# A change to a kernel

A Trainium2 kernel in raw Bass. Each change is traced through the code before it is run; then its result is given, and at the end why.

## The inputs

From the reference program:

~~~python
kernel_name = 'mk_audio_tower_d1_tok_audfeat512_r4_466a31'
~~~

The reference program's inputs, by name, type and shape:

~~~text
x: float32 [8, 750, 128]
L0_tok_W1: float32 [128, 512]
L0_tok_b1: float32 [512]
L0_tok_W2: float32 [512, 512]
L0_tok_b2: float32 [512]
L0_tok_W3: float32 [512, 1]
L0_tok_b3: float32 [1]
L0_attn_norm_w: float32 [1, 1, 128]
L0_attn_w_qkv: float32 [128, 1536]
L0_attn_mem_kv: float32 [2, 8, 64, 8]
L0_attn_w_out: float32 [512, 128]
L0_attn_b_out: float32 [128]
L0_attn_out_norm_w: float32 [1, 1, 128]
L0_ffn_switch_w: float32 [16, 128]
L0_ffn_switch_b: float32 [16]
L0_ffn_expert_w: float32 [16, 128, 128]
L0_ffn_expert_b: float32 [16, 128]
~~~

## The kernel

This version passes the check below. Parts that the changes do not touch are left out, as marked.

~~~python
from contextlib import ExitStack
import numpy as np
import concourse.bass as bass
from concourse import mybir
F32 = mybir.dt.float32
F32R = mybir.dt.float32r
BF16 = mybir.dt.bfloat16
U32 = mybir.dt.uint32
I32 = mybir.dt.int32
ALU = mybir.AluOpType
ACT = mybir.ActivationFunctionType
AX = mybir.AxisListType
class Counted:
    def __init__(self, sem, per):
        self.sem, self.per = sem, per
    def count(self, b, k):
        return b * self.per + k
def after(eng, counted, b, k):
    eng.wait_ge(counted.sem, counted.count(b, k))
def audio_tower(nc, x, W1, b1, W2, b2, W3, b3, norm_w, w_qkv, mem_kv, w_out, b_out, out_norm_w,
                switch_w, switch_b, expert_w, expert_b, out):
    B, T, C = x.shape
    H = W1.shape[1]
    G = T // 2
    TP = 125
    TJ, GJ = T // TP, G // TP
# ... lines 27 to 29 left out
    HEADS, D = mem_kv.shape[1], mem_kv.shape[2]
# ... lines 31 to 33 left out
    NK = G + NM
    KEYS = [slice(a, min(a + 128, NK)) for a in range(0, NK, 128)]
    TOKS = [slice(a, min(a + 128, G)) for a in range(0, G, 128)]
    KJ = len(KEYS)
    MEM = G - TOKS[-1].start
    E = switch_w.shape[0]
    CAP = int(1.2 * B * G / E)
    SLOT_ROWS = B - 2
    N = SLOT_ROWS * G
    TS = 120
    ROOM = 2 * TS
    SLOTS = E * ROOM
    EPS = 1e-5
    ROOT_C = float(C) ** 0.5
# ... lines 48 to 53 stand in the diff
        def counted(name, per):
            return Counted(ctx.enter_context(nc.semaphore(name)), per)
        def sem(name):
            return ctx.enter_context(nc.semaphore(name))
        slot_x = nc.dram_tensor("slot_x", [SLOTS + N, C], F32, kind="Internal").ap()
        slot_y = nc.dram_tensor("slot_y", [SLOTS, C], F32, kind="Internal").ap()
        psA = [ctx.enter_context(nc.psum_tensor(f"psA{i}", [128, 512], F32)) for i in range(2)]
        psB = [ctx.enter_context(nc.psum_tensor(f"psB{i}", [128, 512], F32)) for i in range(2)]
        psC = [ctx.enter_context(nc.psum_tensor(f"psC{i}", [128, 512], F32)) for i in range(4)]
        ident = sb("ident", [128, 128])
        ones = sb("ones", [128, 128])
# ... lines 65 to 68 left out
        neg_g = sb("neg_g", [TP, G])
# ... lines 70 to 94 left out
        part32 = sb("part32", [64, TS], F32R)
        ebs = sb("ebs", [E, C])
        zero = eb_parts[0:TS].bitcast(F32).rearrange("p (e c) -> p e c", e=E)
# ... lines 98 to 113 left out
        A = sb("A", [TP, TJ, G])
# ... lines 115 to 120 left out
        xh = sb("xh", [C, G + 1], F32R); xl = sb("xl", [C, G + 1], F32R)
# ... lines 122 to 145 left out
        xfT = sb("xfT", [C, G])
# ... lines 147 to 166 left out
        sx_a = ewf[0:TS]
        sx_b = h2b[0:TS].rearrange("p k n -> p (k n)").rearrange("p (e c) -> p e c", e=E)
        ya = h1[0:TS].rearrange("p k i t -> p (k i t)")[:, 0:E * C].rearrange("p (e c) -> p e c", e=E)
        yb = A[0:TS].rearrange("p j g -> p (j g)")[:, 0:E * C].rearrange("p (e c) -> p e c", e=E)
# ... lines 171 to 181 left out
        last_only = [t[:, i * G:(i + 1) * G] for t in wide for i in range(t.shape[1] // G)][0:E]
        ring = [t[:].rearrange("p j c -> p (j c)")[:, i * G:(i + 1) * G] for t in (xt_all, xs_all, dx_all) for i in range(2)] + [b2_all[:, 0:G], W3_all[:, 0:G]]
        only = {PRIOR: [ring[e % RING] for e in range(E)], LAST: last_only}
        rmw = osq
        ohT = {PRIOR: neg_g[0:E, :], LAST: kT[0:E, 0, 0:G]}
# ... lines 187 to 213 left out
        c_ctx = counted("c_ctx", 1); c_cba = counted("c_cba", 1); c_cbd = counted("c_cbd", 1)
        c_m = counted("c_m", 1); c_rk = counted("c_rk", 1); c_ms = counted("c_ms", 1)
        c_fin = counted("c_fin", 1); c_o = counted("c_o", 1); c_ss = counted("c_ss", 3); c_rs2 = counted("c_rs2", 1); c_ro = counted("c_ro", 2)
        c_on = counted("c_on", 3); c_h2 = counted("c_h2", 1)
        c_bn2 = counted("c_bn2", 3); c_mv2 = counted("c_mv2", 1); c_var2 = counted("c_var2", 1); c_rs3 = counted("c_rs3", 1); c_xf = counted("c_xf", 1)
        c_xft = counted("c_xft", 1); c_xfc = counted("c_xfc", 1); c_lg = counted("c_lg", 1); c_lb = counted("c_lb", 1)
        c_mx = counted("c_mx", 1); c_eq = counted("c_eq", 2); c_rm = counted("c_rm", 1); c_oh = counted("c_oh", 1)
        c_ls = counted("c_ls", 1); c_le = counted("c_le", 1); c_sume = counted("c_sume", 1); c_rp = counted("c_rp", 1)
        c_cnt = counted("c_cnt", 4); c_pos = counted("c_pos", 1); c_pp = counted("c_pp", 2)
        c_keep = counted("c_keep", 1); c_idx = counted("c_idx", 9); c_sct = counted("c_sct", 48)
# ... lines 224 to 230 stand in the diff
        s_only = {b: sem(f"s_only{b}") for b in (PRIOR, LAST)}; s_dense = {b: sem(f"s_dense{b}") for b in (PRIOR, LAST)}
        ROW_ORDER = [PRIOR, 0, 1, 2, LAST, 3, 4, 5]
        block = ctx.enter_context(nc.Block())
        def bank_xf(b):
            return psC[2] if row_is(b, LAST) else psA[1]
        def bank_lg(b):
            if row_is(b, PRIOR):
# ... lines 238 to 244 stand in the diff
            return psC[2] if row_is(b, LAST) else psA[1]
        def xf_turned(b):
            return W1f[:, 0:G] if row_is(b, LAST) else xfT[:]
        def row_is(b, row):
            return isinstance(b, int) and b == row
        def ends(b):
            return row_is(b, LAST - 1) or row_is(b, LAST)
        def bank_warp(b):
            return psA[0] if row_is(b, LAST) else psC[2]
        def bank_xn(b):
            return psA[1] if row_is(b, LAST) else psC[1]
        def bank_vq(b, j):
            return psC[1] if row_is(b, LAST) and j == 2 else psC[(2 + j) % 4]
        def bank_v(b, j):
            return psC[(0, 2, 3)[j]] if row_is(b, LAST) else bank_vq(b, j)
        def bank_k(b, p):
            return psC[(0, 2, 3, 1)[p]] if row_is(b, LAST) else psC[(1 + p) % 4]
        def h2_slot(j):
            return j % 4
        def h2_before(j):
            return j + 4 if j < 2 else j
        def half_cols(j):
            c = (j % GJ) * TP
            return j // GJ, slice(c, c + TP)
        def before(b):
            return None if isinstance(b, int) and b == 0 else b - 1
        def has_next(m):
            return not isinstance(m, int) or m < LAST
        def pipeline(eng, step, ending, setup):
            def rows(i):
                return [b if 0 <= b < B else None for b in (i + 1, i, i - 1, i - 2)]
            step(*rows(-1))
            setup()
            for i in range(2):
                step(*rows(i))
            for i in range(2, B - 2):
                step(i + 1, i, i - 1, i - 2)
            step(*rows(B - 2))
            ending()
        @block.sync
        def _(sp):
            WIDE = TP // 16 * 16
            def load_tokens(b, prev):
                if prev is not None:
                    after(sp, c_xt, prev, 2)
                    after(sp, c_dx, prev, 1)
                for p in (slice(0, WIDE), slice(WIDE, TP)):
                    sp.dma_start(xt[p], x[bass.ds(b, 1)].rearrange("o (p j) c -> p (o j) c", j=TJ)[p]).then_inc(c_x.sem, 16)
            def load_next_tokens(b, prev):
                if prev is not None:
                    after(sp, c_dx, prev, 1)
                sp.dma_start(xs[0:TP - 1, 0, :],
                             x[bass.ds(b, 1)].rearrange("o (p j) c -> p (o j) c", j=TJ)[1:TP, 0, :]).then_inc(c_xs.sem, 16)
            load_tokens(0, None)
            sp.dma_start(W2f, W2.rearrange("(k p) n -> p k n", p=128)).then_inc(s_w2, 16)
            for dst, src in ((b2r, b2.partition_broadcast(TP)), (W3r, W3.rearrange("h o -> (o h)").partition_broadcast(TP))):
                sp.dma_start(dst, src).then_inc(s_w3, 16)
            sp.wait_ge(s_zero, 1)
# ... lines 303 to 305 left out
            for dst, src in ((b3r[:], b3.partition_broadcast(TP)),
# ... lines 307 to 314 left out
                sp.dma_start(dst, src, allow_slow_non_contiguous=True).then_inc(s_wr, 16)
            sp.wait_ge(s_zero, 2)
            for i in range(2):
                rows = SLOTS // 2
                sp.dma_start(slot_x[i * rows:(i + 1) * rows].rearrange("(p r) c -> p r c", p=TS), zero).then_inc(s_zfill, 16)
            for b in range(2, B):
                load_tokens(b, b - 1)
                load_next_tokens(b, b - 1)
                if b == 2:
                    sp.wait_ge(s_prepc, 6)
                    sp.dma_start(ewf[0:64].rearrange("p e c -> p (e c)"),
                                 expert_b.rearrange("e c -> (e c)").partition_broadcast(64)).then_inc(s_eb, 16)
            after(sp, c_sct, SLOT_ROWS - 1, 48)
            after(sp, c_z, LAST, TJ)
            sp.wait_ge(s_ebl, 2)
            for i in range(2):
                part = slot_x[i * 8 * ROOM:(i + 1) * 8 * ROOM].rearrange("(e s) c -> s e c", s=ROOM)
                sp.dma_start(sx_a[:, 8 * i:8 * i + 8, :], part[0:TS]).then_inc(s_sx[i], 16)
                sp.dma_start(sx_b[:, 8 * i:8 * i + 8, :], part[TS:ROOM]).then_inc(s_sx[i], 16)
            for i in range(4):
# ... lines 335 to 341 stand in the diff
                sp.dma_start(out[b].rearrange("(j p) c -> p j c", p=TP), yg[b]).then_inc(s_out, 16)
            sp.wait_ge(s_out, 16 * B)
        @block.gpsimd
        def _(pool):
            pool.memset(ident[:], 0.0).then_inc(s_csel, 1)
            pool.wait_ge(s_csel, 1)
            pool.affine_select(out=ident[:], in_=ident[:], compare_op=ALU.not_equal, fill=1.0, base=0,
                               pattern=[[-1, 128]], channel_multiplier=1).then_inc(s_ident, 1)
            pool.memset(xTh[:, :, HALF:HP].bitcast(F32), 0.0).then_inc(s_const, 1)
            pool.memset(xTl[:, :, HALF:HP].bitcast(F32), 0.0).then_inc(s_const, 1)
# ... lines 352 to 360 left out
            pool.iota(neg_g[:], pattern=[[-1, G]], base=0, channel_multiplier=0,
# ... lines 362 to 372 left out
            pool.memset(parts[:], 1.0 / G).then_inc(s_const, 1)
            pool.memset(cbd[:], 0.0).then_inc(s_const, 1)
            pool.memset(cnt[:], 0.0).then_inc(s_const, 1)
            pool.memset(xh[:, G:G + 1].bitcast(F32), 0.0).then_inc(s_const, 1)
            pool.memset(xl[:, G:G + 1].bitcast(F32), 0.0).then_inc(s_const, 1)
# ... lines 378 to 395 left out
            def norm2(b, prev):
                after(pool, c_ss, b, 3)
                if prev is not None:
                    after(pool, c_ro, prev, 1)
                pool.tensor_tensor(rs2[:, 0], ss[:], p_half, ALU.pow).then_inc(c_rs2.sem, 1)
# ... lines 401 to 414 left out
            def scatter(b, prev):
                pool.wait_ge(s_zfill, 32)
                after(pool, c_pp, b, 2)
# ... lines 418 to 434 left out
                pool.tensor_scalar(tok[:], tok[:], float(G), None, ALU.add).then_inc(c_idx.sem, 1)
# ... lines 436 to 441 left out
            def step(m, f, k, r):
                if f is not None:
                    sigmoid_pow(f, before(f))
                if r is not None:
                    scatter(r, before(r))
                if f is not None:
                    norm1(f, before(f))
                if k is not None:
                    norm2(k, before(k))
                if m is not None:
                    differences(m, before(m))
# ... lines 453 to 460 stand in the diff
            def ending():
                sigmoid_pow(LAST, PRIOR)
                scatter(PRIOR - 1, PRIOR - 2)
                norm1(LAST, PRIOR)
# ... lines 465 to 481 stand in the diff
            def copy(out_, in_):
                return nc.scalar.activation(out_, in_, ACT.Copy)
            def x_hi(b, prev, i):
                after(act, c_xt, b, i + 1)
                if prev is not None:
                    after(act, c_l1, prev, 8)
                copy(xTh[:, i, 0:HALF], psA[i][:, 0:HALF]).then_inc(c_xth.sem, 1)
            def gelu1(b, prev, i, k):
                n = i * HK + k
                after(act, c_l1, b, n + 1)
                if prev is not None and k == 0:
                    after(act, c_h1l, prev, i + 1)
                nc.scalar.activation(h1[:, k, i, :], psA[n % 2][:, 0:HP], ACT.Gelu, bias=b1c[:, k:k + 1]).then_inc(c_g1.sem, 1)
# ... lines 495 to 498 left out
            def take_h(b, prev):
# ... lines 500 to 503 left out
                copy(h[:].rearrange("p j c -> p (j c)"), bank_warp(b)[0:TP, 0:GJ * C]).then_inc(c_h.sem, 1)
            def xn_hi(b, prev):
# ... lines 506 to 508 left out
                copy(xh[:, 0:G], bank_xn(b)[:, 0:G]).then_inc(c_xh.sem, 1)
            def take_v(b, prev, j):
# ... lines 511 to 514 left out
                copy(v[0:n, j, :], bank_v(b, j)[0:n, :]).then_inc(c_vc.sem, 1)
# ... lines 516 to 525 left out
            def route_exp(b, prev):
                after(act, c_ls, b, 1)
                nc.scalar.activation(le[:].rearrange("p j e -> p (j e)"), le[:].rearrange("p j e -> p (j e)"),
                                     ACT.Exp).then_inc(c_le.sem, 1)
            def take_kt(b, prev, j):
# ... lines 531 to 534 left out
                copy(kT[0:n, j, :], psC[j][0:n, :]).then_inc(c_kta.sem, 1)
            def take_qt(b, prev, j):
                after(act, c_qt, b, j + 1)
                if prev is not None:
                    after(act, c_fin, prev, 1)
                copy(qT[:, j, :, :].rearrange("p a t -> p (a t)"), psC[j][:, 0:PAIRS * TP]).then_inc(c_qtc.sem, 1)
            def take_ctx(b, prev):
                after(act, c_ctx, b, 1)
                if prev is not None:
                    after(act, c_m, prev, 1)
                copy(cbd[D:128, :, D:128], psC[0][D:128, :].rearrange("p (a d) -> p a d", a=PAIRS)[:, :, D:128]).then_inc(c_cba.sem, 1)
                if ends(b):
                    copy(cbd[0:D, :, 0:D], psC[0][0:D, :].rearrange("p (a d) -> p a d", a=PAIRS)[:, :, 0:D]).then_inc(c_cbd.sem, 1)
            def take_xft(b, prev):
# ... lines 549 to 551 left out
                copy(xf_turned(b), bank_xf(b)[:, 0:G]).then_inc(c_xfc.sem, 1)
            def setup():
                act.wait_ge(s_prept, 1)
                copy(mvT[:], psC[0][0:NM, 0:HID]).then_inc(s_prepc, 1)
                act.wait_ge(s_prept, 2)
                copy(swT[:], psC[1][:, 0:E]).then_inc(s_prepc, 1)
                for i in range(4):
                    act.wait_ge(s_prept, 3 + i)
                    copy(ewT[:, 4 * i:4 * i + 4, :], psC[2 + i % 2][:].rearrange("p (e f) -> p e f", e=4)).then_inc(s_prepc, 1)
# ... lines 561 to 566 left out
            def upper_biases():
                act.wait_ge(s_eb, 16)
                act.wait_ge(s_zfill, 32)
                copy(eb_parts[0:64], ewf[0:64].rearrange("p e c -> p (e c)")).then_inc(s_ebh, 1)
            def take_tokens(p):
                act.wait_ge(s_ext, p + 1)
                if p == 0:
                    after(act, c_h1l, LAST, 2)
                if p >= 2:
                    act.wait_ge(s_ey, p - 1)
                copy(sxT[:, p % 2, :], psA[0][:, 0:2 * ROOM]).then_inc(s_exc, 1)
            def take_outputs(p):
                if p == 0:
                    after(act, c_h1l, LAST, 2)
                    after(act, c_warp, LAST, 1)
                act.wait_ge(s_ey, p + 1)
# ... lines 583 to 589 stand in the diff
                    gelu1(m, before(m), 0, 1)
                if f is not None:
                    gelu2(f, 5)
                if k is not None:
                    take_kt(k, before(k), 0)
                if m is not None:
                    gelu1(m, before(m), 0, 2)
                if k is not None:
                    take_kt(k, before(k), 1)
                if m is not None:
# ... lines 600 to 606 left out
                if k is not None:
                    for j in range(GJ):
                        take_qt(k, before(k), j)
                    take_ctx(k, before(k))
# ... lines 611 to 638 left out
                if k is not None:
                    route_exp(k, before(k))
                if m is not None:
                    gelu2(m, 4)
            def ending():
                f, k = LAST, PRIOR
# ... lines 645 to 648 left out
                take_ctx(k, before(k))
                for j in range(GJ):
                    take_qt(k, before(k), j)
# ... lines 652 to 658 left out
                take_outputs(0)
                take_tokens(2)
                key_exp(f, before(f), 0)
                take_xft(k, before(k))
                take_outputs(1)
                key_exp(f, before(f), 1)
                take_tokens(3)
                key_exp(f, before(f), 2)
                take_outputs(2)
                key_exp(f, before(f), 3)
                take_tokens(4)
# ... lines 670 to 688 stand in the diff
            act.dma_start(b1c[:], b1.rearrange("(k p) -> p k", p=128), allow_slow_non_contiguous=True).then_inc(s_b1, 16)
            for i in range(2):
                x_hi(0, None, i)
            act.wait_ge(s_b1, 16)
            pipeline(act, step, ending, setup)
        @block.tensor
        def _(pe):
            mm = nc.tensor.matmul
            def split(ps, wh, wl, mh, ml):
                mm(ps, wh, ml, start=True, stop=False)
                mm(ps, wl, mh, start=False, stop=False)
                return mm(ps, wh, mh, start=False, stop=True)
            def x_transposed(b, prev, i, k):
# ... lines 702 to 706 left out
                for j in range(GJ):
                    last = nc.tensor.transpose(psA[i][:, j * TP:(j + 1) * TP], xt[:, GJ * i + j, :], ident[0:TP, 0:TP])
                last.then_inc(c_xt.sem, 1)
            def layer1(b, prev, i, k):
# ... lines 711 to 717 left out
                split(psA[n % 2][:, 0:HP], W1h[:, w], W1l[:, w], xTh[:, i, :], xTl[:, i, :]).then_inc(c_l1.sem, 1)
            def layer2(b, prev, j):
# ... lines 720 to 727 left out
                ps = psB[j % 2][0:TP, :]
                for k in range(HK):
                    hi, lo = h1h[:, k, i, cols], h1l[:, k, i, cols]
                    mm(ps, lo, W2h[:, k, :], start=k == 0, stop=False)
                    mm(ps, hi, W2l[:, k, :], start=False, stop=False)
                    last = mm(ps, hi, W2h[:, k, :], start=False, stop=k == HK - 1)
                last.then_inc(c_l2.sem, 1)
            def sums(b, prev):
# ... lines 736 to 741 left out
                mm(psC[3][0:TP, 0:1], tri[:], pre[:, TJ - 1:TJ], start=True, stop=True)
                mm(psC[3][0:TP, 1:2], parts[:], pre[:, TJ - 1:TJ], start=True, stop=True).then_inc(c_cs.sem, 1)
            def warp(b, prev):
                after(pe, c_clip, b, 1)
                after(pe, c_dx, b, 1)
                if row_is(b, LAST):
# ... lines 748 to 756 left out
            def xn_transposed(b, prev):
                after(pe, c_xn, b, 1)
                if row_is(b, LAST):
                    after(pe, c_g1, b, 8)
                    after(pe, c_xfc, b - 2, 1)
                elif prev is not None:
                    after(pe, c_ms, prev, 1)
# ... lines 764 to 766 left out
            def values(b, prev, j):
# ... lines 768 to 770 left out
                if row_is(b, LAST):
# ... lines 772 to 779 left out
                ps = bank_v(b, j)[0:cols.stop - cols.start, :]
                split(ps, xh[:, cols], xl[:, cols], Wqh[:, w], Wql[:, w]).then_inc(c_v.sem, 1)
            def queries(b, prev, j):
                if not row_is(b, LAST):
# ... lines 784 to 789 left out
                else:
                    after(pe, c_ms, prev, 1)
                ps = bank_vq(b, j)[0:TP, :]
                cols, w = slice(j * TP, (j + 1) * TP), slice(0, HID)
                split(ps, xh[:, cols], xl[:, cols], Wqh[:, w], Wql[:, w]).then_inc(c_q.sem, 1)
            def keys(b, prev, p):
# ... lines 796 to 799 left out
                if row_is(b, LAST) and p == 0:
# ... lines 801 to 803 left out
                split(bank[:, 0:G + 1], Wqh[:, w], Wql[:, w], xh[:], xl[:])
                mm(bank[:, G:NK], ident[:], mkv[:, 0, p, :], start=True, stop=True).then_inc(c_k.sem, 1)
            def k_transposed(b, prev, j):
                after(pe, c_ke, b, 4)
                if row_is(b, LAST) and j != 1:
                    after(pe, c_vc, b, 1 if j == 0 else 2)
                if j == 1 and prev is not None and not row_is(b, LAST):
                    after(pe, c_pp, prev, 1)
                n = KEYS[j].stop - KEYS[j].start
                for p in range(PAIRS):
                    last = nc.tensor.transpose(psC[j][0:n, p * 128:(p + 1) * 128], ek[:, p, KEYS[j]], ident[:])
                last.then_inc(c_kt.sem, 1)
            def q_transposed(b, prev, j):
                after(pe, c_qn, b, 1)
                after(pe, c_kta, b, j + 1)
                if ends(b) and j == 0:
                    after(pe, c_cba, b, 1)
                    after(pe, c_cbd, b, 1)
                for p in range(PAIRS):
                    last = nc.tensor.transpose(psC[j][:, p * TP:(p + 1) * TP], q[:, j, p * 128:(p + 1) * 128],
                                               ident[0:TP, 0:TP])
                last.then_inc(c_qt.sem, 1)
            def context(b, prev):
# ... lines 827 to 830 left out
                if not ends(b):
                    after(pe, c_qtc, b, 1)
                for p in range(PAIRS):
                    d = slice(p * 128, (p + 1) * 128)
                    for j in range(KJ):
                        n = KEYS[j].stop - KEYS[j].start
                        last = mm(psC[0][:, d], v[0:n, j, d], kT[0:n, j, d], start=j == 0, stop=j == KJ - 1)
                last.then_inc(c_ctx.sem, 1)
            def fold(b, prev):
# ... lines 840 to 842 left out
                for p in range(PAIRS):
                    last = mm(psC[1][:, p * C:(p + 1) * C], cbd[:, p, :], wo[:, p, :], start=True, stop=True)
                last.then_inc(c_m.sem, 1)
            def attend(b, prev):
                after(pe, c_ms, b, 1)
                after(pe, c_qtc, b, 3)
                for j in range(GJ):
                    for p in range(PAIRS):
                        last = mm(psC[0][0:TP, j * C:(j + 1) * C], qT[:, j, p, :], m[:, p, :], start=p == 0, stop=p == PAIRS - 1)
                last.then_inc(c_fin.sem, 1)
            def xf_transposed(b, m):
# ... lines 854 to 856 left out
                if row_is(b, LAST):
                    after(pe, c_qtc, b, 3)
                if row_is(b, PRIOR):
# ... lines 860 to 862 left out
                last.then_inc(c_xft.sem, 1)
            def logits(b, m):
                after(pe, c_xfc, b, 1)
                if m is not None:
                    after(pe, c_g1, m, 7)
                if row_is(b, LAST):
                    after(pe, c_vc, b, KJ)
                for j in range(GJ):
                    last = mm(bank_lg(b)[0:TP, j * E:(j + 1) * E], xf_turned(b)[:, j * TP:(j + 1) * TP], swT[:], start=True, stop=True)
                last.then_inc(c_lg.sem, 1)
# ... lines 873 to 878 stand in the diff
                mm(ps, tri_b[:], oh[:].rearrange("p j e -> p (j e)"), start=True, stop=False)
                mm(ps, ones_b[:], cnt[:, 0:GJ, :].rearrange("p j e -> p (j e)"), start=False, stop=True).then_inc(c_pos.sem, 1)
            def setup():
                pe.wait_ge(s_wr, 16 * N_WR)
                for p in range(PAIRS):
                    last = nc.tensor.transpose(psC[0][0:NM, p * 128:(p + 1) * 128], mkv[:, 1, p, :], ident[:])
                last.then_inc(s_prept, 1)
                nc.tensor.transpose(psC[1][:, 0:E], swf[:], ident[0:E, 0:E]).then_inc(s_prept, 1)
                for i in range(4):
                    if i >= 2:
                        pe.wait_ge(s_prepc, 1 + i)
                    for k in range(4):
                        last = nc.tensor.transpose(psC[2 + i % 2][:, k * 128:(k + 1) * 128], ewf[:, 4 * i + k, :], ident[:])
# ... lines 892 to 897 left out
            def expert_tokens(p):
# ... lines 899 to 902 left out
                else:
                    pe.wait_ge(s_exc, p)
                for i in range(2):
                    nc.tensor.transpose(psA[0][:, i * ROOM:i * ROOM + TS], sx_a[:, 2 * p + i, :], ident[0:TS, 0:TS])
                    last = nc.tensor.transpose(psA[0][:, i * ROOM + TS:(i + 1) * ROOM], sx_b[:, 2 * p + i, :], ident[0:TS, 0:TS])
                last.then_inc(s_ext, 1)
            def expert_products(p):
                pe.wait_ge(s_exc, p + 1)
                if p == 0:
                    pe.wait_ge(s_ebl, 2)
                if p < 2:
# ... lines 914 to 920 stand in the diff
                for i in range(2):
                    w = ewT[:, 2 * p + i, :]
                    mm(ps[0:TS, i * C:(i + 1) * C], xT[:, i * ROOM:i * ROOM + TS], w, start=False, stop=False)
                    last = mm(ps[0:TS, (2 + i) * C:(3 + i) * C], xT[:, i * ROOM + TS:(i + 1) * ROOM], w, start=False, stop=i == 1)
                last.then_inc(s_ey, 1)
            def chosen_on_rows(b):
                pe.wait_ge(s_rmw[b], 1)
                if b == PRIOR:
                    after(pe, c_xfc, b, 1)
                    after(pe, c_lb, b, 1)
                    after(pe, c_pp, b, 1)
                for j in range(GJ):
                    last = nc.tensor.transpose(bank_chosen(b)[:, j * TP:(j + 1) * TP], rmw[:, j, :], ident[0:TP, 0:TP])
                last.then_inc(s_rmt[b], 1)
            def dense_bias(b):
# ... lines 936 to 945 stand in the diff
                    mm(banks_dense(b)[j][0:TP, 0:C], ohT[b][:, j * TP:(j + 1) * TP], ebs[:], start=True, stop=False)
            def dense(b, e):
                pe.wait_ge(s_only[b], e + 2)
                for j in range(GJ):
                    last = mm(banks_dense(b)[j][0:TP, 0:C], only[b][e][:, j * TP:(j + 1) * TP], ewT[:, e, :], start=False, stop=e == E - 1)
                last.then_inc(s_dense[b], 1)
            def step(m, f, k, r):
                if m is not None:
                    layer1(m, before(m), 0, 0)
                    layer1(m, before(m), 0, 1)
# ... lines 956 to 967 left out
                if k is not None:
                    for j in range(GJ):
                        q_transposed(k, before(k), j)
# ... lines 971 to 1015 left out
                if k is not None:
                    positions(k, f)
            def ending():
                f, k = LAST, PRIOR
# ... lines 1020 to 1023 left out
                for j in range(GJ):
                    q_transposed(k, before(k), j)
# ... lines 1026 to 1036 left out
                expert_products(1)
                expert_tokens(2)
                xf_transposed(k, None)
                keys(f, before(f), 2)
                expert_products(2)
                expert_tokens(3)
                keys(f, before(f), 3)
                logits(k, None)
                expert_products(3)
                expert_tokens(4)
                for j in range(GJ):
# ... lines 1048 to 1082 stand in the diff
                x_transposed(0, None, i, None)
            pe.wait_ge(s_const, 2)
            pe.wait_ge(s_prep, 2)
            pipeline(pe, step, ending, setup)
        @block.vector
        def _(dve):
            vec = nc.vector
            def setup():
                dve.wait_ge(s_wr, 16 * N_WR)
                vec.tensor_scalar(Wqf, Wqf, nwc[:, 0:1], ROOT_C, ALU.mult, ALU.mult).then_inc(s_prep, 1)
                vec.tensor_scalar(onr[:], onr[:], ROOT_C, None, ALU.mult).then_inc(s_prep, 1)
# ... lines 1094 to 1099 left out
            def x_lo(b, prev, i):
# ... lines 1101 to 1103 left out
                vec.tensor_tensor(xTl[:, i, 0:HALF], psA[i][:, 0:HALF], xTh[:, i, 0:HALF], ALU.subtract).then_inc(c_xtl.sem, 1)
# ... lines 1105 to 1111 left out
            def bias2(b, prev, j):
# ... lines 1113 to 1117 left out
                vec.tensor_tensor(h2b[:, h2_slot(j), :], psB[j % 2][0:TP, :], b2r, ALU.add).then_inc(c_b2.sem, 1)
# ... lines 1119 to 1140 left out
            def lengths(b, prev):
                after(dve, c_cs, b, 1)
                vec.reciprocal(rt[:], psC[3][0:TP, 1:2]).then_inc(c_rt.sem, 1)
# ... lines 1144 to 1146 left out
                vec.tensor_scalar(cs[:], pre[:, 0:TJ], psC[3][0:TP, 0:1], rt[:, 0:1], ALU.add, ALU.mult).then_inc(c_csn.sem, 1)
            def warp_weights(b, prev):
# ... lines 1149 to 1155 left out
                vec.tensor_scalar(A[:, :, 0:G - 1], A[:, :, 0:G - 1], 1.0, None, ALU.min).then_inc(c_clip.sem, 1)
# ... lines 1157 to 1193 left out
            def xn_lo(b, prev):
                after(dve, c_xh, b, 1)
                vec.tensor_tensor(xl[:, 0:G], bank_xn(b)[:, 0:G], xh[:, 0:G], ALU.subtract).then_inc(c_xl.sem, 1)
            def query_max(b, prev, j):
                after(dve, c_q, b, j + 1)
                ps = bank_vq(b, j)[0:TP, :].rearrange("p (h d) -> p h d", h=HEADS)
                vec.tensor_reduce(qm[:, j, :], ps, AX.X, ALU.max).then_inc(c_qm.sem, 1)
# ... lines 1201 to 1203 left out
                vec.tensor_tensor(q[:, j, :].rearrange("p (h d) -> p h d", h=HEADS), ps,
# ... lines 1205 to 1222 left out
            def take_ctx(b, prev):
                after(dve, c_ctx, b, 1)
                if prev is not None:
                    after(dve, c_m, prev, 1)
                vec.tensor_copy(cbd[0:D, :, 0:D], psC[0][0:D, :].rearrange("p (a d) -> p a d", a=PAIRS)[:, :, 0:D]).then_inc(c_cbd.sem, 1)
            def key_sum(b, prev):
                after(dve, c_ke, b, 4)
                if prev is not None:
                    after(dve, c_ms, prev, 1)
                vec.reciprocal(rk[:], ksum[:]).then_inc(c_rk.sem, 1)
            def take_m(b, prev):
# ... lines 1234 to 1237 left out
                vec.tensor_tensor(m[:], psC[1][:].rearrange("p (a c) -> p a c", a=PAIRS),
                                  rk[:].unsqueeze(2).to_broadcast([128, PAIRS, C]), ALU.mult).then_inc(c_ms.sem, 1)
            def out_norm(b, prev):
# ... lines 1241 to 1243 left out
                vec.tensor_tensor(o[:], psC[0][0:TP, 0:GJ * C].rearrange("p (j c) -> p j c", j=GJ),
# ... lines 1245 to 1281 left out
            def normal2(b, prev):
                after(dve, c_mv2, b, 1)
                after(dve, c_rs3, b, 1)
                if prev is not None:
                    after(dve, c_xft, prev, 1)
                    if prev < SLOT_ROWS:
# ... lines 1288 to 1298 left out
            def route(b, prev):
# ... lines 1300 to 1311 left out
                if prev is not None and prev < SLOT_ROWS:
# ... lines 1313 to 1319 left out
            def place_in_expert(b, prev):
                after(dve, c_pos, b, 1)
                vec.tensor_tensor(pp[:], bank_pos(b)[0:TP, 0:GJ * E].rearrange("p (j e) -> p j e", j=GJ), oh[:], ALU.mult).then_inc(c_pp.sem, 1)
                after(dve, c_pp, b, 1)
                if prev is not None and prev < SLOT_ROWS:
                    after(dve, c_idx, prev, 2)
                vec.tensor_reduce(pos[:], pp[:], AX.X, ALU.add).then_inc(c_pp.sem, 1)
                after(dve, c_pp, b, 2)
                if prev is not None:
                    if prev < SLOT_ROWS:
# ... lines 1330 to 1337 left out
            def keep_base(b, prev):
                after(dve, c_rp, b, 1)
                after(dve, c_keep, b, 1)
                ckb = ck[:, bass.ds(b * GJ, GJ)]
                vec.tensor_tensor(ckb, keep[:], rp[:], ALU.mult).then_inc(c_ck.sem, 1)
                after(dve, c_ck, b, 1)
                vec.tensor_tensor(nk[:], rp[:], ckb, ALU.subtract).then_inc(c_ck.sem, 1)
                after(dve, c_ck, b, 2)
                for j in range(GJ):
                    vec.scalar_tensor_tensor(base[:, bass.ds(b * GJ + j, 1), :].rearrange("p o c -> p (o c)"), xf[:, j, :], nk[:, j:j + 1], h2[:, j, :],
                                             ALU.mult, ALU.add).then_inc(c_base.sem, 1)
            def x_lo_next(m):
                if has_next(m):
                    for i in range(2):
                        x_lo(m + 1, m, i)
            def spread_choice(b):
                after(dve, c_rm, b, 1)
                after(dve, c_h2, b, 1)
                vec.tensor_copy(rmw[:], rm[:].unsqueeze(2).to_broadcast([TP, GJ, C])).then_inc(s_rmw[b], 1)
            def lower_biases():
# ... lines 1358 to 1363 stand in the diff
                    after(dve, c_fin, b, 1)
                    after(dve, c_ctx, b, 1)
                    dve.wait_ge(s_ext, E // 2)
                    dve.wait_ge(s_ey, E // 2)
                else:
                    after(dve, c_clip, LAST, 1)
                    after(dve, c_warp, LAST, 1)
                    after(dve, c_xt, LAST, 2)
                    after(dve, c_z, LAST, TJ)
                vec.tensor_scalar(ohT[b], bank_chosen(b)[0:E, 0:G], rank_e[:, 0:1], None, ALU.is_equal).then_inc(s_only[b], 1)
                after(dve, c_xfc, b, 1)
            def own_tokens(b, e):
                if b == PRIOR and e >= RING:
                    dve.wait_ge(s_dense[b], e - RING + 1)
                vec.scalar_tensor_tensor(only[b][e], bank_chosen(b)[:, 0:G], float(E - e), xf_turned(b), ALU.is_equal, ALU.mult).then_inc(s_only[b], 1)
            def finish_row(b):
                if b < SLOT_ROWS:
                    dve.wait_ge(s_yg[b], 16 * GJ)
                    y = [yg[b][:, j, :] for j in range(GJ)]
                else:
                    dve.wait_ge(s_dense[b], E)
                    y = [ps[0:TP, 0:C] for ps in banks_dense(b)]
# ... lines 1386 to 1391 left out
            def step(m, f, k, r):
# ... lines 1393 to 1404 left out
                if k is not None:
                    take_ctx(k, before(k))
# ... lines 1407 to 1415 left out
                if r is not None:
                    probability(r, before(r))
                    keep_base(r, before(r))
# ... lines 1419 to 1465 left out
            def ending():
                f, k, r = LAST, PRIOR, PRIOR - 1
# ... lines 1468 to 1478 left out
                keep_base(r, before(r))
# ... lines 1480 to 1486 left out
                query_max(f, k, 0)
                normal2(k, r)
                query_max(f, k, 1)
                query_max(f, k, 2)
                for p in range(PAIRS):
                    key_max(f, k, p)
                take_logits(k, r)
                route(k, r)
                spread_choice(k)
                keep_h(f, k)
# ... lines 1497 to 1531 stand in the diff
                for b in range(3, SLOT_ROWS):
                    finish_row(b)
            dve.wait_ge(s_w1, 16)
            vec.tensor_copy(W1h[:], W1f[:]).then_inc(s_prep, 1)
            dve.wait_ge(s_prep, 1)
            vec.tensor_tensor(W1l[:], W1f[:], W1h[:], ALU.subtract).then_inc(s_prep, 1)
            for i in range(2):
                x_lo(0, None, i)
            dve.wait_ge(s_w2, 16)
            vec.tensor_copy(W2h[:], W2f).then_inc(s_prep, 1)
            dve.wait_ge(s_prep, 3)
# ... lines 1543 to 1565 left out
~~~

## The check

Each version is built for the chip and then run in the instruction-level simulator with its race detector on. The run must end, and the outputs must be finite and agree with the reference within bounds. A version can fail by a data race, a semaphore race, a deadlock, NaN or inf, wrong values, a read of memory that it has not written, or a refusal by the build. The simulator fills memory that was never written with NaN and refuses most reads of bytes that still belong to an earlier tile. The race detector takes semaphore waits and drains, with what follows from them, as order. Queue order serves between TensorE's matmuls and transposes, except in the row-tile case below; on another engine it does not order a compute instruction's write after an earlier compute instruction's read, whatever the distance. It also counts as data races, when nothing orders them, two engines on one PSUM bank and 32-partition quadrant, reads included; two matmuls from different row tiles of one tiling mode into one bank and quadrant; and two Pool instructions in which different Q7 cores both read or both write the same 16 partitions, the cores being counted from each operand's start partition. A wait on an engine's compute instruction covers its earlier compute instructions. Most reads of SBUF or PSUM bytes last written under another tensor's name are refused, padding included.

## Change 1, to the kernel above

~~~diff
--- before.py
+++ after.py
@@ -48,6 +48,7 @@
     LAST = B - 1
     PRIOR = B - 2
     RING = 8
+    SHARED = 4
     with ExitStack() as ctx:
         def sb(name, shape, dt=F32):
             return ctx.enter_context(nc.sbuf_tensor(name, shape, dt))
@@ -224,7 +225,7 @@
         c_ck = counted("c_ck", 2); c_base = counted("c_base", 3)
         s_sx = [sem(f"s_sx{i}") for i in range(2)]
         s_ebh = sem("s_ebh"); s_ebl = sem("s_ebl")
-        s_ext = sem("s_ext"); s_exc = sem("s_exc"); s_ey = sem("s_ey"); s_ya = sem("s_ya"); s_yb = sem("s_yb")
+        s_ext = sem("s_ext"); s_exc = sem("s_exc"); s_ey = sem("s_ey"); s_ya = sem("s_ya"); s_yb = sem("s_yb"); s_yc = sem("s_yc")
         s_yst = sem("s_yst"); s_yg = [sem(f"s_yg{b}") for b in range(SLOT_ROWS)]
         s_res = sem("s_res"); s_out = sem("s_out")
         s_rmw = {b: sem(f"s_rmw{b}") for b in (PRIOR, LAST)}; s_rmt = {b: sem(f"s_rmt{b}") for b in (PRIOR, LAST)}
@@ -238,7 +239,7 @@
                 return psA[1][:, G + 1:]
             return psC[3] if row_is(b, LAST) else psA[0]
         def bank_pos(b):
-            return psA[1][:, G + 1 + GJ * E:] if row_is(b, PRIOR) else psC[1]
+            return psA[1][:, G + 1 + GJ * E:] if ends(b) else psC[1]
         def banks_dense(b):
             return (psC[0], psC[1], psC[3]) if row_is(b, LAST) else (psA[0], psB[0], psB[1])
         def bank_chosen(b):
@@ -335,7 +336,10 @@
                 part = slot_y[i * 4 * ROOM:(i + 1) * 4 * ROOM].rearrange("(e s) c -> s e c", s=ROOM)
                 sp.wait_ge(s_ya, 2 * (i + 1))
                 sp.dma_start(part[0:TS], ya[:, 4 * i:4 * i + 4, :]).then_inc(s_yst, 16)
-                sp.wait_ge(s_yb, 2 * (i + 1))
+                if 2 * i < SHARED:
+                    sp.wait_ge(s_yb, 2 * (i + 1))
+                else:
+                    sp.wait_ge(s_yc, 2 * (i + 1) - SHARED)
                 sp.dma_start(part[TS:ROOM], yb[:, 4 * i:4 * i + 4, :]).then_inc(s_yst, 16)
             for n, b in enumerate(ROW_ORDER):
                 sp.wait_ge(s_res, n + 1)
@@ -453,8 +457,8 @@
                 if k is not None:
                     norm3(k, before(k))
                     counts(k, before(k))
-            def fetch(b):
-                for j in range(GJ):
+            def fetch(b, first, end):
+                for j in range(first, end):
                     pool.indirect_dma_start(out=yg[b][:, j, :], out_offset=None, in_=slot_y,
                                             in_offset=bass.IndirectOffsetOnAxis(ap=idx_g[:, b * GJ + j:b * GJ + j + 1], axis=0),
                                             bounds_check=SLOTS - 1, oob_is_err=True).then_inc(s_yg[b], 16)
@@ -465,17 +469,17 @@
                 norm2(PRIOR, PRIOR - 1)
                 norm3(PRIOR, PRIOR - 1)
                 counts(PRIOR, PRIOR - 1)
+                norm2(LAST, PRIOR)
                 after(pool, c_idx, SLOT_ROWS - 1, 9)
                 pool.wait_ge(s_yst, 128)
-                fetch(0)
-                fetch(1)
-                norm2(LAST, PRIOR)
-                fetch(2)
+                fetch(0, 0, 2)
                 norm3(LAST, PRIOR)
-                fetch(3)
+                fetch(0, 2, GJ)
+                fetch(1, 0, GJ)
                 counts(LAST, PRIOR)
-                for b in range(4, SLOT_ROWS):
-                    fetch(b)
+                fetch(2, 0, GJ)
+                for b in range(3, SLOT_ROWS):
+                    fetch(b, 0, GJ)
             pipeline(pool, step, ending, lambda: pool.wait_ge(s_const, N_CONST))
         @block.scalar
         def _(act):
@@ -583,7 +587,8 @@
                 pair = slice(2 * p, 2 * p + 2)
                 ps = psB[p % 2][0:TS, :].rearrange("p (e c) -> p e c", c=C)
                 copy(ya[:, pair, :], ps[:, 0:2, :]).then_inc(s_ya, 1)
-                copy(yb[:, pair, :], ps[:, 2:4, :]).then_inc(s_yb, 1)
+                if p < SHARED:
+                    copy(yb[:, pair, :], ps[:, 2:4, :]).then_inc(s_yb, 1)
             def step(m, f, k, r):
                 if m is not None:
                     gelu1(m, before(m), 0, 0)
@@ -670,19 +675,19 @@
                 for j in range(GJ):
                     take_v(f, before(f), j)
                 take_outputs(3)
-                route_exp(k, before(k))
                 take_tokens(5)
                 for j in range(KJ):
                     take_kt(f, k, j)
+                route_exp(k, before(k))
                 take_outputs(4)
                 take_tokens(6)
                 take_outputs(5)
+                take_ctx(f, k)
                 take_tokens(7)
-                take_ctx(f, k)
                 take_outputs(6)
+                for j in range(GJ):
+                    take_qt(f, k, j)
                 take_outputs(7)
-                for j in range(GJ):
-                    take_qt(f, k, j)
                 take_xft(f, k)
                 route_exp(f, k)
             act.dma_start(W1f[:], W1).then_inc(s_w1, 16)
@@ -873,6 +878,8 @@
             def positions(b, f):
                 after(pe, c_oh, b, 1)
                 after(pe, c_cnt, b, 4)
+                if row_is(b, LAST):
+                    after(pe, c_pp, b - 1, 1)
                 if f is not None:
                     after(pe, c_ke, f, 1)
                 ps = bank_pos(b)[0:TP, 0:GJ * E]
@@ -914,7 +921,10 @@
                     after(pe, c_b2, LAST, TJ)
                 else:
                     pe.wait_ge(s_ya, p - 1)
-                    pe.wait_ge(s_yb, p - 1)
+                    if p - 2 < SHARED:
+                        pe.wait_ge(s_yb, p - 1)
+                    else:
+                        pe.wait_ge(s_yc, p - 1 - SHARED)
                 ps, xT = psB[p % 2], sxT[:, p % 2, :]
                 bias = eb_parts[0:64, 2 * p * C:2 * (p + 1) * C].unsqueeze(1).to_broadcast([64, 2, 2 * C])
                 mm(ps[0:TS, :].rearrange("p (t n) -> p t n", t=2), part32[:], bias, start=True, stop=False)
@@ -936,10 +946,10 @@
                 if b == PRIOR:
                     pe.wait_ge(s_exc, E // 2)
                     pe.wait_ge(s_ya, E // 2)
-                    pe.wait_ge(s_yb, E // 2)
+                    pe.wait_ge(s_yc, E // 2 - SHARED)
                 else:
                     after(pe, c_o, LAST, 1)
-                    after(pe, c_pp, LAST, 1)
+                    after(pe, c_ms, LAST, 1)
                     after(pe, c_lb, LAST, 1)
                 pe.wait_ge(s_only[b], 1)
                 for j in range(GJ):
@@ -1048,35 +1058,35 @@
                     values(f, before(f), j)
                 expert_products(4)
                 expert_tokens(5)
+                positions(k, None)
                 for j in range(KJ):
                     k_transposed(f, k, j)
                 expert_products(5)
                 expert_tokens(6)
                 context(f, k)
-                positions(k, None)
+                chosen_on_rows(k)
                 expert_products(6)
                 expert_tokens(7)
+                for j in range(GJ):
+                    q_transposed(f, k, j)
                 expert_products(7)
-                chosen_on_rows(k)
-                for j in range(GJ):
-                    q_transposed(f, k, j)
                 fold(f, k)
                 dense_bias(k)
-                for e in range(3):
-                    dense(k, e)
                 attend(f, k)
-                for e in range(3, 11):
+                for e in range(11):
                     dense(k, e)
                 xf_transposed(f, None)
-                for e in range(11, 14):
-                    dense(k, e)
+                dense(k, 11)
+                dense(k, 12)
                 logits(f, None)
-                for e in range(14, E):
+                for e in range(13, E):
                     dense(k, e)
                 chosen_on_rows(f)
+                dense_bias(f)
+                for e in range(4):
+                    dense(f, e)
                 positions(f, None)
-                dense_bias(f)
-                for e in range(E):
+                for e in range(4, E):
                     dense(f, e)
             pe.wait_ge(s_ident, 1)
             for i in range(2):
@@ -1358,6 +1368,10 @@
                 vec.tensor_scalar(part32[:], ones[0:64, 0:TS], 1.0 / 32, None, ALU.mult).then_inc(s_ebl, 1)
                 dve.wait_ge(s_ebh, 1)
                 vec.tensor_tensor(eb_parts[32:64], ewf[32:64].rearrange("p e c -> p (e c)"), eb_parts[32:64], ALU.subtract).then_inc(s_ebl, 1)
+            def take_outputs(p):
+                dve.wait_ge(s_ey, p + 1)
+                ps = psB[p % 2][0:TS, :].rearrange("p (e c) -> p e c", c=C)
+                vec.tensor_copy(yb[:, 2 * p:2 * p + 2, :], ps[:, 2:4, :]).then_inc(s_yc, 1)
             def own_experts(b):
                 dve.wait_ge(s_rmt[b], 1)
                 if b == LAST:
@@ -1497,35 +1511,43 @@
                 key_sum(f, k)
                 query_sum(f, k)
                 query_norm(f, k)
+                take_outputs(4)
                 place_in_expert(k, r)
                 probability(k, r)
+                keep_base(k, r)
+                take_outputs(5)
                 own_experts(k)
-                for e in range(4):
+                for e in range(3):
                     own_tokens(k, e)
+                take_outputs(6)
+                for e in range(3, 6):
+                    own_tokens(k, e)
+                take_outputs(7)
                 take_m(f, k)
-                keep_base(k, r)
-                for e in range(4, 10):
+                for e in range(6, 8):
                     own_tokens(k, e)
                 out_norm(f, k)
-                for e in range(10, 12):
+                for e in range(8, 10):
                     own_tokens(k, e)
                 residual(f, k)
                 moments2(f, k)
-                for e in range(12, 14):
+                for e in range(10, 13):
                     own_tokens(k, e)
                 normal2(f, k)
-                for e in range(14, E):
+                for e in range(13, E):
                     own_tokens(k, e)
                 take_logits(f, k)
                 route(f, k)
                 spread_choice(f)
+                own_experts(f)
+                for e in range(8):
+                    own_tokens(f, e)
                 probability(f, k)
                 place_in_expert(f, k)
-                own_experts(f)
-                for e in range(E):
+                for e in range(8, E):
                     own_tokens(f, e)
+                keep_base(f, k)
                 finish_row(PRIOR)
-                keep_base(f, k)
                 for b in range(3):
                     finish_row(b)
                 finish_row(LAST)
~~~

### Trace

**Step 1. The hunks, in order.**
- `SHARED = 4` is a new constant.
- New semaphore `s_yc`.
- `bank_pos` for LAST moves from `psC[1]` to the tail of `psA[1]`.
- SP: stores of `yb` wait on `s_yb` for i = 0, 1 and on `s_yc` for i = 2, 3.
- Pool: `fetch` takes a j range; `norm2(LAST)`, `norm3(LAST)` and `counts(LAST)` shift among the gathers.
- ACT `take_outputs`: the `yb` copy runs only for p < 4.
- ACT ending: `route_exp(k)`, `take_ctx(f)`, `take_tokens(7)` and `take_qt` are reordered.
- PE `positions`: a new wait on `c_pp` of the previous row, for LAST.
- PE `expert_products`: `s_yb` for p − 2 < 4, otherwise `s_yc`.
- PE `dense_bias`: `s_yc` >= 4 for PRIOR; for LAST `c_ms` replaces `c_pp`.
- PE ending: reordered.
- DVE: new `take_outputs(p)`, reading `psB[p % 2]` and writing `yb`.
- DVE ending: calls for p = 4 to 7 are added; `keep_base`, `own_tokens`, `own_experts(f)` and others move.

**Step 2. Counts of s_yb, s_yc and s_ya.**
E = 16, so p runs 0..7. ACT increments `s_ya` 8 times and `s_yb` 4 times; DVE increments `s_yc` 4 times.
SP at i = 1 asks `s_yb` >= 4. At i = 2, 2·3 − 4 = 2, which means p = 4 and 5 are done. At i = 3 it asks 4.
PE at p = 5 asks `s_yb` >= 4 (p = 3 done). At p = 6 it asks `s_yc` >= 1 (p = 4 done), and at p = 7 it asks 2 (p = 5 done). `dense_bias(PRIOR)` asks 8 − 4 = 4.
All are reachable, and each names the right pair. None of these three semaphores has two incrementing engines.

**Step 3. Do ACT and DVE now share a psB bank at the same time?**
PE finishes pair p with `last.then_inc(s_ey, 1)`. For p = 4 the bank is `psB[0]`, partitions 0..119, which covers all four quadrants.
ACT: `act.wait_ge(s_ey, p + 1)`, i.e. 5, then `copy(ya[:, pair, :], ps[:, 0:2, :])`, which reads columns 0..2C−1.
DVE: `dve.wait_ge(s_ey, p + 1)`, also 5, then `vec.tensor_copy(yb[:, 2 * p:2 * p + 2, :], ps[:, 2:4, :])`, which reads the upper columns of the same bank on the same partitions.
Both engines are released by the same increment. Neither function waits on the other's semaphore: DVE does not wait on `s_ya`, and ACT does not wait on `s_yc`.
Disjoint columns do not help. The Trainium skill's PSUM page states that ScalarE and VectorE reading one bank and quadrant together collide, even at disjoint columns and even read against read.

**Step 4. Does a surrounding wait order the two reads indirectly?**
For p = 5, DVE before its copy runs `place_in_expert(k)`, `probability(k)` and `keep_base(k)`. The latest ACT work these reach in the printed chain is `route_exp(k)`, which stands before ACT's `take_outputs(4)`. So DVE does not know of ACT's `ya` copy for p = 5.
In the other direction, ACT before that copy runs `take_outputs(4)` and `take_tokens(6)`, which waits `s_ext` >= 7. PE reaches `expert_tokens(6)` after `expert_products(5)`, whose waits are `s_exc` 6, `s_ya` 4 and `s_yb` 4. None follows DVE's copy of p = 5.
For p = 6, ACT first passes `take_ctx(f)` and `take_tokens(7)`; `expert_tokens(7)` follows `expert_products(6)` on PE, which needs only `s_yc` 1. DVE first passes `own_experts(k)`, held by `s_rmt` from `chosen_on_rows(k)`, which PE issues before `expert_products(6)` and so before ACT's copy of p = 6.
For p = 7, ACT passes `take_qt(f)` through `c_qt`, whose transposes precede `expert_products(7)`. DVE passes `own_tokens(k)` for e = 3..5, below RING, so without a wait on `s_dense`.
Nothing orders the pair in either direction for p = 5, 6 or 7. For p = 4 some of `query_norm` is left out, but the later pairs do not depend on it.

**Step 5. The next PE write into these banks.**
`expert_products(6)` writes `psB[0]` after `s_ya` >= 5 and `s_yc` >= 1, so both reads of p = 4 are complete. `dense_bias(k)` writes `psB` after `s_ya` 8 and `s_yc` 4. These writes are guarded; only the two readers are loose against each other.

**Step 6. Are yb's bytes free when DVE writes them?**
`yb` is a view of `A`. The last use of `A` is the warp of LAST, which PE issued before expert product 4, and `s_ey` >= 5 covers earlier TensorE work. DVE's fp32 PSUM to SBUF copy is a legal operand pair.

**Step 7. Could a cycle stop the run first?**
PE: product 4, tokens 5, `positions(k)`, `k_transposed(f)`, product 5, tokens 6, `context(f)`, `chosen_on_rows(k)`, product 6.
DVE `take_outputs(4)` needs only product 4; then `place_in_expert(k)` needs `c_pos`, already issued by PE. `chosen_on_rows(k)` needs `c_pp` 1 from it.
`probability(k)` needs `route_exp(k)` on ACT, which follows `take_kt(f)`, fed by `k_transposed(f)`. Product 6 needs `s_yc` 1, given before that.
`q_transposed(f, 0)` needs `c_cba` and `c_cbd`; ACT's `take_ctx(f)` now precedes `take_tokens(7)`, so both arrive. Product 7 needs `s_yc` 2, after `keep_base(k)`. No cycle.
Later, `attend(f)` precedes every `dense(k)`, so `out_norm(f)` is reached after own tokens 0..7, which need no ring slot. `own_tokens(k, 8)` needs `s_dense` 1. `dense(k, 10)` needs own token 10, issued before `normal2(f)`; `xf_transposed(f)` follows. `positions(f)` follows `dense(f, 3)`, and DVE has issued eight own tokens of f before it waits for `c_pos`. The order closes.

**Step 8. bank_pos(LAST) in psA[1].**
`positions(f)` comes after `dense(f, 3)`, which waits `s_only[LAST]` >= 5. DVE issues those after all `own_tokens(k)`, the last printed readers of PRIOR's chosen row in `psA[1]`. The new `c_pp` wait covers `place_in_expert(k)`. ACT's earlier reads of `psA[1]` belong to steps before `c_xfc`. No printed line breaks this.

**Step 9. Pool order.**
`norm2(LAST)` now precedes the wait on `s_yst`; it depends on `c_ss` from DVE, and DVE has no wait on a gather before `finish_row`. Each `s_yg[b]` still receives GJ increments of 16.

**Step 10. Weighing.**
The counts, addresses and progress hold up. The forecast is a data race: for p = 5 to 7 the ACT copy to `ya` and the DVE copy to `yb` read one `psB` bank in the same quadrants, released by the same `s_ey` value, with no semaphore between them. It exists on every schedule, and no earlier fault was found.

Verdict before the run: it fails with a data race (chance of passing: 4 in 100).

### Result

The version failed with a data race.

~~~text
PsumBankConflict: PSUM bank conflict (core 0): Activation READ(psB0) and the earlier DVE READ(psB0) both use PSUM bank 2, partitions 0-31, and nothing orders them: the earlier instruction is DVE instruction #839 and engine Activation is only synchronized with DVE instructions through #832.
Prior Instruction I-5839 : DVE TensorCopy wait:S[s_ey]>=5 out=[dt.float32@A_set+1024:[[2250, 120], [1, 256]]] in=[dt.float32@psB0_set+256:[[512, 120], [1, 256]]]  update:S[s_yc]++1
Current Instruction I-1402 : ACT Activation wait:S[s_ey]>=5 out=[dt.float32@h1_set+1024:[[3008, 120], [1, 256]]] in=[dt.float32@psB0_set:[[512, 120], [1, 256]], 0, 1, 0] func=ActivationFunctionType.Copy  update:S[s_ya]++1
~~~

## Trying a fix

Steps 3 and 4 found this fault. The message shows p = 4 already: both copies of `psB0` wait `s_ey` >= 5, and Activation knows DVE only through #832, short of #839. One of the two copies must be ordered after the other; if DVE's copy follows ACT's, `s_ya` >= p + 1 supplies that for all four pairs.

~~~diff
--- before.py
+++ after.py
@@ -1370,5 +1370,5 @@
                 vec.tensor_tensor(eb_parts[32:64], ewf[32:64].rearrange("p e c -> p (e c)"), eb_parts[32:64], ALU.subtract).then_inc(s_ebl, 1)
             def take_outputs(p):
-                dve.wait_ge(s_ey, p + 1)
+                dve.wait_ge(s_ya, p + 1)
                 ps = psB[p % 2][0:TS, :].rearrange("p (e c) -> p e c", c=C)
                 vec.tensor_copy(yb[:, 2 * p:2 * p + 2, :], ps[:, 2:4, :]).then_inc(s_yc, 1)
~~~

ACT increments `s_ya` for pair p after its own `s_ey` wait and its read, so the new wait covers both the product and ACT's copy. The risk is a cycle: ACT's copies 4 to 7 need `route_exp(k)`, tokens 6 and 7 and `take_qt(f)`, but product 6 needs only `s_yc` 1 and product 7 only 2. DVE supplies each before waiting for the matching ACT copy. A hidden fault in the other reorderings remains possible, though none is visible. Chance of passing: 86 in 100.

The patched version passed the check.

The run confirms that waiting on `s_ya` orders all four pairs and that no cycle or hidden fault stops this version; the patched version was not run on a chip. The patch cures the fault and keeps the split of the copies. It gives up the overlap of a pair's two reads, and DVE now also waits behind what precedes ACT's copy. A wait on `s_yc` in ACT's `take_outputs`, before its copies for p >= `SHARED`, is another place, untried.

## Why change 1 failed

The rule, from the check and the Trainium skill's PSUM page, is per bank and quadrant, reads included: two engines may not read one there unless something orders them, whichever columns they take. In the first kernel ACT alone made both copies of each pair, so no second engine read a pair's products.

The race can do harm on a chip too, if the two reads overlap: that page reports a ScalarE read overlapping a VectorE read as `PSUM_COLLISION`, with wrong data. This kernel's timing on a chip is not known.

The trace in hindsight. Step 3 decided it, with its example p = 4 exactly the reported pair. Step 4 left p = 4 open because parts of `query_norm` are not printed; the message settles that. Step 10 names "p = 5 to 7", pairs that the same lines leave unordered, though p = 4 was met first. Step 7's reading of progress still holds with the added wait, as the patched version ran to its end. Steps 6 and 9 rest partly on left-out lines; for step 6, product 2 waits on `s_ya`, and ACT's first copy waits on `c_warp`, which closes it.

To carry over. When the draining of a PSUM bank is split between ScalarE and VectorE, check that a semaphore orders the two reads or that no bank and quadrant is read by both engines; disjoint columns of one bank and quadrant do not separate them.
